# A change to a kernel

A Trainium2 kernel in raw Bass for eight cores. Each change is traced through the code before it is run; then its result is given, and at the end why.

## The inputs

From the reference program:

~~~python
kernel_name = 'mk_vit_tower_d2_tok_img1024_r4_b74220'
~~~

The reference program's inputs, by name, type and shape, before any split over the cores:

~~~text
x: float32 [16, 3, 96, 96]
L0_tok_W1: float32 [768, 256]
L0_tok_b1: float32 [256]
L0_tok_W2: float32 [256, 256]
L0_tok_b2: float32 [256]
L0_attn_qkv_w: float32 [256, 768]
L0_attn_qkv_b: float32 [768]
L0_attn_out_w: float32 [256, 256]
L0_attn_out_b: float32 [256]
L0_attn_w1: float32 [256, 1024]
L0_attn_b1: float32 [1024]
L0_attn_w2: float32 [1024, 256]
L0_attn_b2: float32 [256]
L0_attn_g1: float32 [256]
L0_attn_be1: float32 [256]
L0_attn_g2: float32 [256]
L0_attn_be2: float32 [256]
L0_ffn_shared_up: float32 [2, 128, 256]
L0_ffn_shared_down: float32 [2, 256, 128]
L0_ffn_routed_up: float32 [16, 128, 256]
L0_ffn_routed_down: float32 [16, 256, 128]
L0_ffn_router_w: float32 [16, 256]
L1_attn_Wq: float32 [256, 256]
L1_attn_bq: float32 [256]
L1_attn_Wk: float32 [256, 256]
L1_attn_bk: float32 [256]
L1_attn_Wv: float32 [256, 256]
L1_attn_bv: float32 [256]
L1_attn_Wo: float32 [256, 256]
L1_attn_bo: float32 [256]
L1_ffn_in_proj_w: float32 [4, 768, 256]
L1_ffn_in_proj_b: float32 [4, 768]
L1_ffn_out_proj_w: float32 [4, 256, 256]
L1_ffn_out_proj_b: float32 [4, 256]
L1_ffn_ln1_w: float32 [4, 256]
L1_ffn_ln1_b: float32 [4, 256]
L1_ffn_lin1_w: float32 [4, 1024, 256]
L1_ffn_lin1_b: float32 [4, 1024]
L1_ffn_lin2_w: float32 [4, 256, 1024]
L1_ffn_lin2_b: float32 [4, 256]
L1_ffn_ln2_w: float32 [4, 256]
L1_ffn_ln2_b: float32 [4, 256]
L1_ffn_gate_w: float32 [4, 256]
L1_ffn_gate_b: float32 [4]
~~~

## The kernel

This version passes the check below. Parts that the changes do not touch are left out, as marked.

~~~python
from contextlib import ExitStack
import numpy as np
import concourse.bass as bass
from concourse import mybir
F32 = mybir.dt.float32
ALU = mybir.AluOpType
ACT = mybir.ActivationFunctionType
AX = mybir.AxisListType
P = 128
CORES = 8
IMAGES = 16
IMG = IMAGES // CORES
TOK = 36
T = IMG * TOK
D = 256
C = D // P
HEADS = 16
HD = D // HEADS
PATCH = 768
KP = PATCH // P
FF = 1024
FB = FF // P
W1_PARTS = 3
KW = KP // W1_PARTS
BANK = 512
SHARED, ROUTED, TOPK = 2, 16, 4
MOE = SHARED + ROUTED
EXPERTS, TOP2 = 4, 2
LN_EPS = 1e-5
ATTN_EPS = 1e-6
ROW = 64
PADDED = TOK + ROW
HC = P // HD
HB = HC // 2
STACKS = [3, 3, 3, 3, 2, 2]
STACK = max(STACKS)
STACK_AT = [sum(STACKS[:g]) for g in range(len(STACKS))]
PER_BANK = BANK // P
UP_GROUPS = [(e, min(PER_BANK, MOE - e)) for e in range(0, MOE, PER_BANK)]
WARM = {"load": 4, "norm0": 1, "norm1": 4, "norm2": 6, "heads": 8, "rest": 5, "pieces": 1, "rows": 2, "back": 2,
        "norm4": 8}
def softmax_order():
    return [c * HC + b * HB + s for b in range(2) for c in range(C) for s in range(HB)]
def bias_columns():
    names = [("tok_b1", C), ("g1", C), ("be1", C), ("g2", C), ("be2", C)]
    for e in range(EXPERTS):
        names += [(f"e{e}_bq", C), (f"e{e}_bk", C), (f"e{e}_bv", C), (f"e{e}_b1", FB),
                  (f"e{e}_g1", C), (f"e{e}_be1", C)]
    at, out = 0, {}
    for name, n in names:
        out[name] = (at, n)
        at += n
    return out, at
ROWS = {"tok_b2": D, "l0_qkv_b": 3 * D, "l0_out_b": D, "l0_b1": FF, "l0_b2": D, "l1_qkv_b": 3 * D, "l1_out_b": D,
        "gate_b": EXPERTS}
def row_places():
    at, out = 0, {}
    for name, n in ROWS.items():
        out[name] = slice(at, at + n)
        at += n
    return out, at
# ... lines 62 to 70 left out
    at, source, place = 0, {}, {}
# ... lines 72 to 74 left out
    last = f"e{EXPERTS - 1}_qkv"
# ... lines 76 to 80 left out
HALF = HEADS // 2
FIRST = P // 2
REST = T - FIRST
QUERIES = HALF + 1
PARTS = 2
KEY_SHARE, VALUE_SHARE = 3, 2
PART = HALF // PARTS
MIXED = PART * TOK * HD // D
PIECES = D // HD
MIX_ROWS = IMG * 2 * MIXED
assert PART * TOK * HD == MIXED * D
assert REST * HEADS == P
K_IDENT = 0
K_BLOCK = K_IDENT + P
K_HALF = K_BLOCK + P + HC
K_STACK = K_HALF + HB
K_IMAGE = K_STACK + D
K_FIRST = K_IMAGE + IMG
K_ROLE = K_FIRST + ROUTED
K_SHAPE = K_ROLE + HEADS
# ... lines 101 to 113 left out
def build_tower(nc, patches, weights, biases, rows, residuals, router, gate, be2, constants, out):
# ... lines 115 to 117 left out
    with ExitStack() as ctx:
        def sb(name, shape):
            return ctx.enter_context(nc.sbuf_tensor(name, shape, F32))
        def sem(name):
            return ctx.enter_context(nc.semaphore(name))
        a_bank = [ctx.enter_context(nc.psum_tensor(f"a_bank{i}", [P, BANK], F32)) for i in range(3)]
        s_bank = ctx.enter_context(nc.psum_tensor("s_bank", [P, 2, BANK], F32))
        a_bank += [s_bank[:, 0], s_bank[:, 1]]
        f_bank = [ctx.enter_context(nc.psum_tensor(f"f_bank{i}", [P, BANK], F32)) for i in range(3)]
        w = sb("w", [P, held])
        kc = sb("kc", [P, K_SHAPE])
        bias = sb("bias", [P, nbias])
# ... lines 130 to 142 left out
        minus_half = sb("minus_half", [T, 1])
        rstd = sb("rstd", [T, 2])
        xt = sb("xt", [P, C, T])
        ut = sb("ut", [T, FF])
        hid = sb("hid", [P, FB, T])
        qk = sb("qk", [T, 2 * D])
        den = sb("den", [PADDED, HEADS])
# ... lines 150 to 212 left out
        qt = sb("qt", [P, C, PADDED])
        mx = sb("mx", [PADDED, HEADS])
        on = sb("on", [PADDED, D])
        ot = sb("ot", [P, C, T])
        x1 = sb("x1", [P, C, T])
# ... lines 218 to 224 left out
        norm_centred, norm_ready, norm_ready_act = sem("norm_centred"), sem("norm_ready"), sem("norm_ready_act")
        norm_t_full, norm_t_ready = sem("norm_t_full"), sem("norm_t_ready")
        sum_full = sem("sum_full")
        up_full, up_copied, up_t_full, hid_ready = sem("up_full"), sem("up_copied"), sem("up_t_full"), sem("hid_ready")
        var_ready, rstd_ready = sem("var_ready"), sem("rstd_ready")
        residual_ready = sem("residual_ready")
        half_set, dve_step = sem("half_set"), sem("dve_step")
# ... lines 232 to 251 left out
            sem(n) for n in ("means_ready", "logits_full", "gate_in", "gate_exp", "gate_ready"))
        gate_t_full, gate_t_ready, base_full, base_ready = (
            sem(n) for n in ("gate_t_full", "gate_t_ready", "base_full", "base_ready"))
        first_k_full, first_k_copied = sem("first_k_full"), sem("first_k_copied")
        eqk_full, eqk_copied, ev_full, ev_ready = (sem(n) for n in ("eqk_full", "eqk_copied", "ev_full", "ev_ready"))
        ev_copied, ev_dma = sem("ev_copied"), sem("ev_dma")
        eqk_t_full, q_ready, k_ready = sem("eqk_t_full"), sem("q_ready"), sem("k_ready")
        scores_full, scores_in, exp_ready, p_t_full, p_t_ready = (
            sem(n) for n in ("scores_full", "scores_in", "exp_ready", "p_t_full", "p_t_ready"))
        o_full, o_ready, o_t_full, o_t_ready = (sem(n) for n in ("o_full", "o_ready", "o_t_full", "o_t_ready"))
        attn_full, z1_ready, z1_t_full, x1_ready, x1_b_ready = (
            sem(n) for n in ("attn_full", "z1_ready", "z1_t_full", "x1_ready", "x1_b_ready"))
        eup_full, eup_copied, eup_t_full, relu_act, relu_dve = (
            sem(n) for n in ("eup_full", "eup_copied", "eup_t_full", "relu_act", "relu_dve"))
        gain2_gated, ffn_full, ffn_taken, ffn_centred, acc_ready, out_dma = (
            sem(n) for n in ("gain2_gated", "ffn_full", "ffn_taken", "ffn_centred", "acc_ready", "out_dma"))
        block = ctx.enter_context(nc.Block())
        def weight(name, k, n, cols):
            at = place[name].start + k * n
            return w[:, at + cols.start:at + cols.stop]
        def bc(name, c):
            at = bcol[name][0] + c
            return bias[:, at:at + 1]
        def ident(r, n):
            return kc[r.start:r.stop, K_IDENT + r.start:K_IDENT + r.start + n]
        def qk_banks(e):
            return (f_bank[1], f_bank[0], f_bank[2]) if e == 1 else (a_bank[0], a_bank[1], a_bank[3])
        def up_banks(e):
            if e + 1 < EXPERTS:
                return f_bank[0:2], (f_bank[2], f_bank[0])
            return (a_bank[0], a_bank[2]), (f_bank[2], a_bank[1])
        rows_of = [slice(ROW * i, ROW * i + TOK) for i in range(IMG)]
        toks_of = [slice(TOK * i, TOK * (i + 1)) for i in range(IMG)]
        tokens = slice(0, T)
# ... lines 286 to 288 left out
            def more(self, s, by=1):
                self.n[s.name] = self.n.get(s.name, 0) + by
                self.eng.wait_ge(s, self.n[s.name])
# ... lines 292 to 385 left out
        def _(pe):
            t = Tally(pe)
            def wait_weight(name):
                pe.wait_ge(w_dma[name], 16)
            def project(o, lhs, name, n, cols, kn=C, start=True, stop=True):
                for k in range(kn):
                    last = nc.tensor.matmul(o, lhs[:, k], weight(name, k, n, cols),
                                            start=start and k == 0, stop=stop and k == kn - 1)
                return last
            def transpose_tokens(o, src, n=C):
                for c in range(n):
                    last = nc.tensor.transpose(o[:, T * c:T * (c + 1)], src[:, P * c:P * (c + 1)], ident(tokens, T))
                return last
            def stay_warm(o, wait):
                for _ in range(WARM[wait]):
                    nc.tensor.matmul(o[:, 0:P], zeros[:], zeros[:], start=True, stop=True)
            def add_bias(o, name, cols=slice(None)):
                return nc.tensor.matmul(o, first_row[:, 0:o.shape[0]], row[:, rowat[name]][:, cols], start=True, stop=False)
            def add_residual(o, src, start=False):
                t.more(residual_ready)
                nc.tensor.matmul(o, ident(tokens, T), src, start=start, stop=False)
            def norm_transposed():
                for c in range(C):
                    t.more([norm_ready, norm_ready_act][c])
                    nc.tensor.transpose([a_bank[1], a_bank[3]][c][:, 0:T], z[:, P * c:P * (c + 1)], ident(tokens, T)
                                        ).then_inc(norm_t_full, 1)
# ... lines 412 to 458 left out
                    last = nc.tensor.matmul(f_bank[0][ROW * i:ROW * i + n, (P + HC) * c:(P + HC) * (c + 1)],
                                            xt[:, c, TOK * i:TOK * i + n], kv[:, c, i], start=True, stop=True)
            last.then_inc(y_full, 1)
            add_bias(up_bank[0][0:T, :], "l0_b1", slice(0, BANK))
            pe.wait_ge(y_ready, 1)
            for c in range(C):
                last = nc.tensor.transpose(a_bank[1][:, PADDED * c:PADDED * (c + 1)], y[:, P * c:P * (c + 1)],
                                           ident(slice(0, PADDED), PADDED))
            last.then_inc(y_t_full, 1)
            wait_weight("l0_out")
            pe.wait_ge(y_t_ready, IMG)
            project(total, xt, "l0_out", D, slice(0, D), start=False).then_inc(sum_full, 1)
            add_bias(up_bank[1][0:T, :], "l0_b1", slice(BANK, FF))
            stay_warm(f_bank[2], "norm1")
            norm_transposed()
            pe.wait_ge(residual_ready, 2)
            add_bias(total, "l0_b2")
            wait_weight("l0_up")
            t.more(norm_t_ready, C)
            def ffn_up(b, k):
                last = nc.tensor.matmul(up_bank[b][0:T, :], xt[:, k], weight("l0_up", k, FF, slice(BANK * b, BANK * (b + 1))),
                                        start=False, stop=k == C - 1)
                if k == C - 1:
                    last.then_inc(up_full, 1)
            def ffn_transpose(b):
                pe.wait_ge(up_copied, b + 1)
                transpose_tokens([f_bank[2], f_bank[0]][b], ut[:, BANK * b:], FB // 2).then_inc(up_t_full, 1)
            def ffn_down(first, stop):
                for k in range(first, stop):
                    pe.wait_ge(hid_ready, k // (FB // 2) + 1)
                    last = nc.tensor.matmul(total, hid[:, k], weight("l0_down", k, D, slice(0, D)),
                                            start=False, stop=k == FB - 1)
                return last
            for k in range(C):
                ffn_up(0, k)
            ffn_up(1, 0)
            ffn_transpose(0)
            ffn_up(1, 1)
            add_residual(total, h[:])
            wait_weight("l0_down")
            ffn_down(0, 2)
            ffn_transpose(1)
            ffn_down(2, FB).then_inc(sum_full, 1)
            stay_warm(f_bank[0], "norm2")
            norm_transposed()
            add_residual(total, h[:], start=True)
# ... lines 505 to 594 left out
            pe.wait_ge(mix_ready, PARTS)
            project(total, xt, "l1_out", D, slice(0, D), start=False).then_inc(sum_full, 1)
            stay_warm(f_bank[0], "norm4")
            norm_transposed()
            t.more(norm_t_ready, C)
            def project_qk(e):
                wait_weight(f"e{e}_qkv")
                project(qk_banks(e)[0][0:T, :], xt, f"e{e}_qkv", 3 * D, slice(0, 2 * D)).then_inc(eqk_full, 1)
            def project_first_v(i):
                pe.wait_ge(stacked, 1)
                for k in range(C):
                    last = nc.tensor.matmul(a_bank[2][0:STACK * TOK, D * i:D * (i + 1)],
                                            xt3[:, IMG * k + i].rearrange("p s t -> p (s t)"),
                                            weight("e0_qkv", k, 3 * D, slice(2 * D, 3 * D)),
                                            start=k == 0, stop=k == C - 1)
                if i == IMG - 1:
                    last.then_inc(ev_full, 1)
            def project_v(e):
                project(a_bank[2][0:T, 0:D], xt, f"e{e}_qkv", 3 * D, slice(2 * D, 3 * D)).then_inc(ev_full, 1)
            def transpose_qk(e):
                pe.wait_ge(eqk_copied, e + 1)
                _, q_t, k_t = qk_banks(e)
                transpose_tokens(k_t, qk[:, D:]).then_inc(eqk_t_full, 1)
                transpose_tokens(q_t, qk).then_inc(eqk_t_full, 1)
            def scores(e):
                if e == 0:
                    pe.wait_ge(pads_zero, 2)
                else:
                    pe.wait_ge(attn_taken, e)
                pe.wait_ge(k_ready, C * (e + 1))
                for c in range(C):
                    pe.wait_ge(q_ready, C * e + c + 1)
                    for i in range(IMG):
                        for b in range(2):
                            r = slice(P // 2 * b, P // 2 * (b + 1))
                            last = nc.tensor.matmul(s_bank[ROW * i:ROW * (i + 1), b, HB * TOK * c:HB * TOK * (c + 1)],
                                                    qt[r, c, TOK * i:TOK * i + ROW], kx[r, c, :, toks_of[i]],
                                                    start=True, stop=True)
                            if c == C - 1 and i == IMG - 1:
                                last.then_inc(scores_full, 1)
            def transpose_probs(e):
                pe.wait_ge(exp_ready, e + 1)
                for g, n in enumerate(STACKS):
                    o = a_bank[g // 4][0:n * TOK, PADDED * (g % 4):PADDED * (g % 4 + 1)]
                    last = nc.tensor.transpose(o, ex[:, STACK_AT[g]:STACK_AT[g] + n].rearrange("p n k -> p (n k)"),
                                               ident(slice(0, PADDED), PADDED))
                    if g in (3, len(STACKS) - 1):
                        last.then_inc(p_t_full, 1)
            def probs_values(e):
                pe.wait_ge(ev_ready, e + 1)
                if e == 1:
                    pe.wait_ge(base_ready, 1)
                for g, n in enumerate(STACKS):
                    if g in (0, 4):
                        pe.wait_ge(p_t_ready, 2 * e + g // 4 + 1)
                    f = slice(HD * STACK_AT[g], HD * (STACK_AT[g] + n))
                    for i in range(IMG):
                        last = nc.tensor.matmul(a_bank[2][rows_of[i], f], pt[0:n * TOK, g, rows_of[i]],
                                                v_stack[0:n * TOK, i, f], start=True, stop=True)
                last.then_inc(o_full, 1)
            def transpose_out(e):
                pe.wait_ge(o_ready, IMG * (e + 1))
                for c in range(C):
                    last = nc.tensor.transpose(a_bank[3][:, PADDED * c:PADDED * (c + 1)], on[:, P * c:P * (c + 1)],
                                               ident(slice(0, PADDED), PADDED))
                last.then_inc(o_t_full, 1)
            def project_out(e):
                wait_weight(f"e{e}_out")
                o, last = a_bank[4][0:T, 0:D], e == EXPERTS - 1
                if last:
                    nc.tensor.matmul(o, ident(tokens, T), x_ob[:, e], start=True, stop=False)
                for k in range(C):
                    pe.wait_ge(o_t_ready, C * e + k + 1)
                    product = nc.tensor.matmul(o, ot[:, k], weight(f"e{e}_out", k, D, slice(0, D)),
                                               start=k == 0 and not last, stop=k == C - 1)
                product.then_inc(attn_full, 1)
            def transpose_z1(e):
                pe.wait_ge(z1_ready, e + 1)
                transpose_tokens(f_bank[2], z).then_inc(z1_t_full, 1)
            def up(e, b, first=0, stop=C):
                wait_weight(f"e{e}_up")
                if b and 0 < e < EXPERTS - 1:
                    pe.wait_ge(ffn_taken, e)
                for k in range(first, stop):
                    pe.wait_ge(x1_ready, C * e + k + 1)
                    product = nc.tensor.matmul(up_banks(e)[0][b][0:T, :], x1[:, k],
                                               weight(f"e{e}_up", k, FF, slice(BANK * b, BANK * (b + 1))),
                                               start=k == 0, stop=k == C - 1)
                if stop == C:
                    product.then_inc(eup_full, 1)
            def transpose_up(e, b):
                pe.wait_ge(eup_copied, 2 * e + b + 1)
                transpose_tokens(up_banks(e)[1][b], ut[:, BANK * b:], FB // 2).then_inc(eup_t_full, 1)
            def down(e, first, stop):
                wait_weight(f"e{e}_down")
                o, last = f_bank[1][0:T, 0:D], e == EXPERTS - 1
                for k in range(first, stop):
                    pe.wait_ge([relu_dve, relu_act][k // (FB // 2)], FB // 2 * e + k % (FB // 2) + 1)
                    product = nc.tensor.matmul(o, hid[:, k], weight(f"e{e}_down", k, D, slice(0, D)),
                                               start=k == 0 and not last, stop=k == FB - 1)
                if stop == FB:
                    product.then_inc(ffn_full, 1)
            def finish_attention(n, e):
                if n + 1 < EXPERTS:
                    down(e, 0, 3)
                    transpose_out(n)
                    if n + 2 < EXPERTS:
                        project_qk(n + 2)
                    else:
                        project_v(n + 1)
                    project_out(n)
                    if n + 2 < EXPERTS:
                        project_v(n + 1)
                    transpose_qk(n + 1)
                    down(e, 3, FB)
                    transpose_z1(n)
                    scores(n + 1)
                else:
                    down(e, 0, 2)
                    transpose_out(n)
                    project_out(n)
                    down(e, 2, FB - 1)
                    transpose_z1(n)
                    down(e, FB - 1, FB)
            wait_weight("e0_qkv")
            project(f_bank[2][0:T, 0:D], xt, "e0_qkv", 3 * D, slice(D, 2 * D)).then_inc(first_k_full, 1)
            project(qk_banks(0)[0][0:T, 0:D], xt, "e0_qkv", 3 * D, slice(0, D)).then_inc(eqk_full, 1)
            pe.wait_ge(first_k_copied, 1)
            transpose_tokens(qk_banks(0)[2], qk[:, D:]).then_inc(eqk_t_full, 1)
            add_bias(f_bank[0][0:T, 0:EXPERTS], "gate_b")
            pe.wait_ge(means_ready, 1)
            for c in range(C):
                last = nc.tensor.matmul(f_bank[0][0:T, 0:EXPERTS], xm_t[:, c].rearrange("p i t -> p (i t)"), gt[:, c],
                                        start=False, stop=c == C - 1)
            last.then_inc(logits_full, 1)
            pe.wait_ge(eqk_copied, 1)
            transpose_tokens(qk_banks(0)[1], qk).then_inc(eqk_t_full, 1)
            project_first_v(0)
            scores(0)
            project_first_v(1)
            project_qk(1)
            transpose_probs(0)
            probs_values(0)
            pe.wait_ge(gate_in, 1)
            transpose_qk(1)
            transpose_out(0)
            project_v(1)
            project_out(0)
            project_qk(2)
            scores(1)
            transpose_z1(0)
            pe.wait_ge(ev_copied, 1)
# ... lines 747 to 749 left out
            for e in range(EXPERTS):
                n = e + 1
                up(e, 0)
                if e == 0:
                    pe.wait_ge(eqk_copied, 3)
                    pe.wait_ge(gate_ready, 1)
                    nc.tensor.transpose(a_bank[0][0:EXPERTS, 0:T], gw[:], ident(tokens, T)).then_inc(gate_t_full, 1)
                if n < EXPERTS:
                    up(e, 1)
                    if e == 0:
                        pe.wait_ge(gate_t_ready, 1)
                        nc.tensor.matmul(base, gw_t[:], be2_rows[:], start=False, stop=True).then_inc(base_full, 1)
                    transpose_probs(n)
                    transpose_up(e, 0)
                    transpose_up(e, 1)
                    probs_values(n)
                    finish_attention(n, e)
                else:
                    up(e, 1, 0, 1)
                    transpose_up(e, 0)
                    up(e, 1, 1, C)
                    pe.wait_ge(x1_b_ready, e + 1)
                    nc.tensor.matmul(f_bank[1][0:T, 0:D], ident(tokens, T), x1_b, start=True, stop=False)
                    down(e, 0, 1)
                    transpose_up(e, 1)
                    down(e, 1, FB)
        @block.scalar
        def _(act_e):
            t = Tally(act_e)
# ... lines 779 to 785 left out
            def features(o, c):
                return o[:, T * c:T * (c + 1)]
# ... lines 788 to 791 left out
            def norm_taken(g=None, b=None):
                scale_chunk()
                t.more(norm_t_full)
                if g:
                    a.activation(xt[:, 0], features(a_bank[1], 0), ACT.Identity, scale=bc(g, 0), bias=bc(b, 0)
                                 ).then_inc(norm_t_ready, 1)
                else:
                    a.activation(xt[:, 0], features(a_bank[1], 0), ACT.Copy).then_inc(norm_t_ready, 1)
                t.more(norm_t_full)
# ... lines 801 to 818 left out
            nc.scalar.preload_act_table_set("gelu_and_others")
            for b in range(2):
                act_e.wait_ge(up_full, b + 1)
                a.activation(ut[:, BANK * b:BANK * (b + 1)], [f_bank[1], a_bank[0]][b][0:T, :], ACT.Copy
                             ).then_inc(up_copied, 1)
                act_e.wait_ge(up_t_full, b + 1)
                f = slice(FB // 2 * b, FB // 2 * (b + 1))
                a.activation(hid[:, f].rearrange("p f t -> p (f t)"), [f_bank[2], f_bank[0]][b][:, 0:FB // 2 * T], ACT.Gelu
                             ).then_inc(hid_ready, 1)
            norm_taken()
            nc.scalar.preload_act_table_set("exp_and_others")
            act_e.wait_ge(router_in, 1)
            a.activation(probs[:], a_bank[3][0:T, 0:ROUTED], ACT.Exp, bias=lim[:, 0:1]).then_inc(router_exp, 1)
            moe_bank = [f_bank[0], f_bank[1], f_bank[2], a_bank[4], a_bank[0]]
            for g, (e, n) in enumerate(UP_GROUPS):
# ... lines 834 to 882 left out
            rows_taken(1)
            norm_taken()
            def queries(e):
                act_e.wait_ge(eqk_t_full, 2 * e + 2)
                if e == 0:
                    act_e.wait_ge(pads_zero, 2)
                for c in range(C):
                    a.activation(qt[:, c, 0:T], features(qk_banks(e)[1], c), ACT.Identity, bias=bc(f"e{e}_bq", c)
                                 ).then_inc(q_ready, 1)
            def exponentials(e):
                act_e.wait_ge(scores_in, e + 1)
                a.activation(ex[:], ex[:], ACT.Exp, scale=HD ** -0.5).then_inc(exp_ready, 1)
# ... lines 895 to 902 left out
            def outputs_t(e):
                act_e.wait_ge(o_t_full, e + 1)
                for c in range(C):
                    o_t = a_bank[3][:, PADDED * c:PADDED * c + ROW * IMG].rearrange("p (i r) -> p i r", r=ROW)[:, :, 0:TOK]
                    a.activation(ot[:, c].rearrange("p (i t) -> p i t", t=TOK), o_t, ACT.Identity,
                                 bias=bc(f"e{e}_bv", c)).then_inc(o_t_ready, 1)
            def affine1(e):
                act_e.wait_ge(z1_t_full, e + 1)
                for c in range(C):
                    a.activation(x1[:, c], features(f_bank[2], c), ACT.Identity, scale=bc(f"e{e}_g1", c),
                                 bias=bc(f"e{e}_be1", c)).then_inc(x1_ready, 1)
            def copy_qk(e):
                act_e.wait_ge(eqk_full, e + 1)
                act_e.wait_ge(eqk_t_full, 2 * e)
                a.activation(qk[:], qk_banks(e)[0][0:T, :], ACT.Copy).then_inc(eqk_copied, 1)
            def copy_v(e):
                act_e.wait_ge(ev_full, e + 1)
                if e > 1:
                    act_e.wait_ge(ev_dma, 16 * IMG * STACK * (e - 1))
                a.activation(v_tok, a_bank[2][0:T, 0:D], ACT.Copy).then_inc(ev_copied, 1)
            def up_copy(e, b):
                act_e.wait_ge(eup_full, 2 * e + b + 1)
                a.activation(ut[:, BANK * b:BANK * (b + 1)], up_banks(e)[0][b][0:T, :], ACT.Copy
                             ).then_inc(eup_copied, 1)
            def relus(e):
                act_e.wait_ge(eup_t_full, 2 * e + 2)
                for j in range(FB // 2):
                    a.activation(hid[:, FB // 2 + j], features(up_banks(e)[1][1], j), ACT.Relu, bias=bc(f"e{e}_b1", FB // 2 + j)
                                 ).then_inc(relu_act, 1)
            def finish_attention(n):
                outputs_t(n)
                if n + 1 < EXPERTS:
                    copy_v(n + 1)
                    queries(n + 1)
                if n + 2 < EXPERTS:
                    copy_qk(n + 2)
                affine1(n)
            act_e.wait_ge(eqk_full, 1)
            a.activation(qk[:, 0:D], qk_banks(0)[0][0:T, 0:D], ACT.Copy).then_inc(eqk_copied, 1)
            queries(0)
            exponentials(0)
            probs_t(0)
            copy_qk(1)
            act_e.wait_ge(gate_in, 1)
            a.activation(gw[:], gw[:], ACT.Exp).then_inc(gate_exp, 1)
            act_e.wait_ge(scores_full, 2)
            queries(1)
            outputs_t(0)
            copy_v(1)
            affine1(0)
            copy_qk(2)
            for e in range(EXPERTS):
                n = e + 1
                if n < EXPERTS:
                    exponentials(n)
                up_copy(e, 0)
                if e == 0:
                    act_e.wait_ge(gate_t_full, 1)
                    a.activation(gw_t[:], a_bank[0][0:EXPERTS, 0:T], ACT.Copy).then_inc(gate_t_ready, 1)
                up_copy(e, 1)
                if e == 0:
                    act_e.wait_ge(base_full, 1)
                    a.activation(acc[:], a_bank[2][0:T, 0:D], ACT.Copy).then_inc(base_ready, 1)
                if n < EXPERTS:
                    probs_t(n)
# ... lines 968 to 971 left out
        def _(dve):
# ... lines 973 to 991 left out
            def norm_taken(g=None, b=None):
                t.more(norm_t_full, C)
                if g:
                    v.tensor_scalar(xt[:, 1], a_bank[3][:, 0:T], bc(g, 1), bc(b, 1), ALU.mult, ALU.add
                                    ).then_inc(norm_t_ready, 1)
                else:
                    v.tensor_copy(xt[:, 1], a_bank[3][:, 0:T]).then_inc(norm_t_ready, 1)
# ... lines 999 to 1141 left out
            def values(e):
# ... lines 1143 to 1150 left out
                v.tensor_tensor(v_stack[:], copies,
                                kc[0:m, K_STACK:K_IMAGE].unsqueeze(1).to_broadcast([m, IMG, D]), ALU.mult
                                ).then_inc(ev_ready, 1)
            def keys(e):
                dve.wait_ge(eqk_t_full, 2 * e + 1)
                for c in range(C):
                    kt = qk_banks(e)[2][:, T * c:T * (c + 1)]
                    v.scalar_tensor_tensor(kx[:, c], kt.unsqueeze(1).to_broadcast([P, HB, T]), bc(f"e{e}_bk", c),
                                           kc[:, K_HALF:K_STACK].unsqueeze(2).to_broadcast([P, HB, T]),
                                           ALU.add, ALU.mult).then_inc(k_ready, 1)
            def shift_scores(e):
                dve.wait_ge(scores_full, 2 * (e + 1))
# ... lines 1163 to 1176 left out
                                    a_bank[2][r, 0:D].rearrange("p (n d) -> p n d", d=HD),
                                    mx[r].unsqueeze(2).to_broadcast([TOK, HEADS, HD]), ALU.mult).then_inc(o_ready, 1)
            def relus(e):
                dve.wait_ge(eup_t_full, 2 * e + 1)
                for j in range(FB // 2):
                    v.tensor_scalar(hid[:, j], up_banks(e)[1][0][:, T * j:T * (j + 1)], bc(f"e{e}_b1", j),
                                    0.0, ALU.add, ALU.max).then_inc(relu_dve, 1)
            def norms(n, e=None):
                if n < EXPERTS:
# ... lines 1186 to 1217 left out
                v.scalar_tensor_tensor(acc[:], xe[:], rstd[:, 1:2], acc[:], ALU.mult, ALU.add).then_inc(acc_ready, 1)
            dve.wait_ge(pads_zero, 2)
            v.memset(lg[:], -3e38)
            dve.wait_ge(first_k_full, 1)
            v.tensor_copy(qk[:, D:], f_bank[2][0:T, 0:D]).then_inc(first_k_copied, 1)
            keys(0)
            shift_scores(0)
            values(0)
# ... lines 1226 to 1255 left out
def head_columns(order):
    return np.concatenate([np.arange(HD * n, HD * (n + 1)) for n in order])
def kernel(**inputs):
# ... lines 1259 to 1272 left out
    w["l1_qkv"] = np.concatenate([a[f"L1_attn_W{n}"].T for n in "qkv"], axis=1)
    w["l1_out"] = a["L1_attn_Wo"].T
    vectors = {"tok_b1": a["L0_tok_b1"], "g1": a["L0_attn_g1"], "be1": a["L0_attn_be1"],
               "g2": a["L0_attn_g2"], "be2": a["L0_attn_be2"]}
    for e in range(EXPERTS):
        f = {n: a[f"L1_ffn_{n}"][e] for n in ("in_proj_w", "in_proj_b", "out_proj_w", "out_proj_b", "lin1_w", "lin1_b",
                                              "lin2_w", "lin2_b", "ln1_w", "ln1_b")}
# ... lines 1280 to 1285 left out
    source, _, _, _ = weight_pieces()
    bcol, _ = bias_columns()
    row = {"tok_b2": a["L0_tok_b2"], "l0_qkv_b": a["L0_attn_qkv_b"], "l0_out_b": a["L0_attn_out_b"],
           "l0_b1": a["L0_attn_b1"], "l0_b2": a["L0_attn_b2"],
           "l1_qkv_b": np.concatenate([a["L1_attn_bq"], a["L1_attn_bk"], a["L1_attn_bv"]]),
           "l1_out_b": a["L1_attn_bo"], "gate_b": a["L1_ffn_gate_b"]}
    shared = {
# ... lines 1293 to 1304 left out
    args = [nc.dram_tensor(k, v.shape, mybir.dt.from_np(v.dtype), kind="ExternalInput").ap() for k, v in maps[0].items()]
    out = nc.dram_tensor("out", (T, D), F32, kind="ExternalOutput").ap()
# ... lines 1307 to 1311 left out
~~~

## The check

Each version is built for the chip and then run in the instruction-level simulator with its race detector on. The run must end, and the outputs must be finite and agree with the reference within bounds. A version can fail by a data race, a semaphore race, a deadlock, NaN or inf, wrong values, a read of memory that it has not written, or a refusal by the build. The simulator fills memory that was never written with NaN and refuses most reads of bytes that still belong to an earlier tile.

## Change 1, to the kernel above

~~~diff
--- before.py
+++ after.py
@@ -37,12 +37,13 @@
 STACK_AT = [sum(STACKS[:g]) for g in range(len(STACKS))]
 PER_BANK = BANK // P
 UP_GROUPS = [(e, min(PER_BANK, MOE - e)) for e in range(0, MOE, PER_BANK)]
+TILE = 64
 WARM = {"load": 4, "norm0": 1, "norm1": 4, "norm2": 6, "heads": 8, "rest": 5, "pieces": 1, "rows": 2, "back": 2,
         "norm4": 8}
 def softmax_order():
     return [c * HC + b * HB + s for b in range(2) for c in range(C) for s in range(HB)]
 def bias_columns():
-    names = [("tok_b1", C), ("g1", C), ("be1", C), ("g2", C), ("be2", C)]
+    names = [("tok_b1", C), ("g1", C), ("be1", C), ("g2", C), ("be2", C), ("l0_b1", FB)]
     for e in range(EXPERTS):
         names += [(f"e{e}_bq", C), (f"e{e}_bk", C), (f"e{e}_bv", C), (f"e{e}_b1", FB),
                   (f"e{e}_g1", C), (f"e{e}_be1", C)]
@@ -51,7 +52,7 @@
         out[name] = (at, n)
         at += n
     return out, at
-ROWS = {"tok_b2": D, "l0_qkv_b": 3 * D, "l0_out_b": D, "l0_b1": FF, "l0_b2": D, "l1_qkv_b": 3 * D, "l1_out_b": D,
+ROWS = {"tok_b2": D, "l0_qkv_b": 3 * D, "l0_out_b": D, "l0_b2": D, "l1_qkv_b": 3 * D, "l1_out_b": D,
         "gate_b": EXPERTS}
 def row_places():
     at, out = 0, {}
@@ -143,7 +144,6 @@
         minus_half = sb("minus_half", [T, 1])
         rstd = sb("rstd", [T, 2])
         xt = sb("xt", [P, C, T])
-        ut = sb("ut", [T, FF])
         hid = sb("hid", [P, FB, T])
         qk = sb("qk", [T, 2 * D])
         den = sb("den", [PADDED, HEADS])
@@ -225,7 +225,7 @@
         norm_centred, norm_ready, norm_ready_act = sem("norm_centred"), sem("norm_ready"), sem("norm_ready_act")
         norm_t_full, norm_t_ready = sem("norm_t_full"), sem("norm_t_ready")
         sum_full = sem("sum_full")
-        up_full, up_copied, up_t_full, hid_ready = sem("up_full"), sem("up_copied"), sem("up_t_full"), sem("hid_ready")
+        up_full, hid_ready = sem("up_full"), sem("hid_ready")
         var_ready, rstd_ready = sem("var_ready"), sem("rstd_ready")
         residual_ready = sem("residual_ready")
         half_set, dve_step = sem("half_set"), sem("dve_step")
@@ -252,17 +252,15 @@
             sem(n) for n in ("means_ready", "logits_full", "gate_in", "gate_exp", "gate_ready"))
         gate_t_full, gate_t_ready, base_full, base_ready = (
             sem(n) for n in ("gate_t_full", "gate_t_ready", "base_full", "base_ready"))
-        first_k_full, first_k_copied = sem("first_k_full"), sem("first_k_copied")
-        eqk_full, eqk_copied, ev_full, ev_ready = (sem(n) for n in ("eqk_full", "eqk_copied", "ev_full", "ev_ready"))
+        ev_full, ev_ready = sem("ev_full"), sem("ev_ready")
         ev_copied, ev_dma = sem("ev_copied"), sem("ev_dma")
-        eqk_t_full, q_ready, k_ready = sem("eqk_t_full"), sem("q_ready"), sem("k_ready")
+        k_full, q_full, q_ready, k_ready = sem("k_full"), sem("q_full"), sem("q_ready"), sem("k_ready")
         scores_full, scores_in, exp_ready, p_t_full, p_t_ready = (
             sem(n) for n in ("scores_full", "scores_in", "exp_ready", "p_t_full", "p_t_ready"))
         o_full, o_ready, o_t_full, o_t_ready = (sem(n) for n in ("o_full", "o_ready", "o_t_full", "o_t_ready"))
         attn_full, z1_ready, z1_t_full, x1_ready, x1_b_ready = (
             sem(n) for n in ("attn_full", "z1_ready", "z1_t_full", "x1_ready", "x1_b_ready"))
-        eup_full, eup_copied, eup_t_full, relu_act, relu_dve = (
-            sem(n) for n in ("eup_full", "eup_copied", "eup_t_full", "relu_act", "relu_dve"))
+        eup_full, relu_act, relu_dve = (sem(n) for n in ("eup_full", "relu_act", "relu_dve"))
         gain2_gated, ffn_full, ffn_taken, ffn_centred, acc_ready, out_dma = (
             sem(n) for n in ("gain2_gated", "ffn_full", "ffn_taken", "ffn_centred", "acc_ready", "out_dma"))
         block = ctx.enter_context(nc.Block())
@@ -274,12 +272,11 @@
             return bias[:, at:at + 1]
         def ident(r, n):
             return kc[r.start:r.stop, K_IDENT + r.start:K_IDENT + r.start + n]
-        def qk_banks(e):
-            return (f_bank[1], f_bank[0], f_bank[2]) if e == 1 else (a_bank[0], a_bank[1], a_bank[3])
-        def up_banks(e):
-            if e + 1 < EXPERTS:
-                return f_bank[0:2], (f_bank[2], f_bank[0])
-            return (a_bank[0], a_bank[2]), (f_bank[2], a_bank[1])
+        def q_bank(e):
+            return f_bank[0] if e == 1 else a_bank[1]
+        def k_bank(e):
+            return f_bank[2] if e == 1 else a_bank[3]
+        eup_bank = [f_bank[0], f_bank[2]]
         rows_of = [slice(ROW * i, ROW * i + TOK) for i in range(IMG)]
         toks_of = [slice(TOK * i, TOK * (i + 1)) for i in range(IMG)]
         tokens = slice(0, T)
@@ -392,6 +389,14 @@
                     last = nc.tensor.matmul(o, lhs[:, k], weight(name, k, n, cols),
                                             start=start and k == 0, stop=stop and k == kn - 1)
                 return last
+            def project_transposed(o, rhs, name, n, first, blocks):
+                for j in range(blocks):
+                    for k in range(C):
+                        for s in range(0, P, TILE):
+                            at = first + P * j + s
+                            last = nc.tensor.matmul(o[s:s + TILE, T * j:T * (j + 1)], weight(name, k, n, slice(at, at + TILE)),
+                                                    rhs[:, k], start=k == 0, stop=k == C - 1)
+                return last
             def transpose_tokens(o, src, n=C):
                 for c in range(n):
                     last = nc.tensor.transpose(o[:, T * c:T * (c + 1)], src[:, P * c:P * (c + 1)], ident(tokens, T))
@@ -459,7 +464,6 @@
                     last = nc.tensor.matmul(f_bank[0][ROW * i:ROW * i + n, (P + HC) * c:(P + HC) * (c + 1)],
                                             xt[:, c, TOK * i:TOK * i + n], kv[:, c, i], start=True, stop=True)
             last.then_inc(y_full, 1)
-            add_bias(up_bank[0][0:T, :], "l0_b1", slice(0, BANK))
             pe.wait_ge(y_ready, 1)
             for c in range(C):
                 last = nc.tensor.transpose(a_bank[1][:, PADDED * c:PADDED * (c + 1)], y[:, P * c:P * (c + 1)],
@@ -468,37 +472,21 @@
             wait_weight("l0_out")
             pe.wait_ge(y_t_ready, IMG)
             project(total, xt, "l0_out", D, slice(0, D), start=False).then_inc(sum_full, 1)
-            add_bias(up_bank[1][0:T, :], "l0_b1", slice(BANK, FF))
             stay_warm(f_bank[2], "norm1")
             norm_transposed()
             pe.wait_ge(residual_ready, 2)
             add_bias(total, "l0_b2")
             wait_weight("l0_up")
             t.more(norm_t_ready, C)
-            def ffn_up(b, k):
-                last = nc.tensor.matmul(up_bank[b][0:T, :], xt[:, k], weight("l0_up", k, FF, slice(BANK * b, BANK * (b + 1))),
-                                        start=False, stop=k == C - 1)
-                if k == C - 1:
-                    last.then_inc(up_full, 1)
-            def ffn_transpose(b):
-                pe.wait_ge(up_copied, b + 1)
-                transpose_tokens([f_bank[2], f_bank[0]][b], ut[:, BANK * b:], FB // 2).then_inc(up_t_full, 1)
-            def ffn_down(first, stop):
-                for k in range(first, stop):
-                    pe.wait_ge(hid_ready, k // (FB // 2) + 1)
-                    last = nc.tensor.matmul(total, hid[:, k], weight("l0_down", k, D, slice(0, D)),
-                                            start=False, stop=k == FB - 1)
-                return last
-            for k in range(C):
-                ffn_up(0, k)
-            ffn_up(1, 0)
-            ffn_transpose(0)
-            ffn_up(1, 1)
+            for b in range(2):
+                project_transposed(up_bank[b], xt, "l0_up", FF, BANK * b, FB // 2).then_inc(up_full, 1)
             add_residual(total, h[:])
             wait_weight("l0_down")
-            ffn_down(0, 2)
-            ffn_transpose(1)
-            ffn_down(2, FB).then_inc(sum_full, 1)
+            for k in range(FB):
+                pe.wait_ge(hid_ready, k + 1)
+                last = nc.tensor.matmul(total, hid[:, k], weight("l0_down", k, D, slice(0, D)),
+                                        start=False, stop=k == FB - 1)
+            last.then_inc(sum_full, 1)
             stay_warm(f_bank[0], "norm2")
             norm_transposed()
             add_residual(total, h[:], start=True)
@@ -597,9 +585,12 @@
             stay_warm(f_bank[0], "norm4")
             norm_transposed()
             t.more(norm_t_ready, C)
-            def project_qk(e):
+            def project_k(e):
                 wait_weight(f"e{e}_qkv")
-                project(qk_banks(e)[0][0:T, :], xt, f"e{e}_qkv", 3 * D, slice(0, 2 * D)).then_inc(eqk_full, 1)
+                project_transposed(k_bank(e), xt, f"e{e}_qkv", 3 * D, D, C).then_inc(k_full, 1)
+            def project_q(e):
+                wait_weight(f"e{e}_qkv")
+                project_transposed(q_bank(e), xt, f"e{e}_qkv", 3 * D, 0, C).then_inc(q_full, 1)
             def project_first_v(i):
                 pe.wait_ge(stacked, 1)
                 for k in range(C):
@@ -611,11 +602,6 @@
                     last.then_inc(ev_full, 1)
             def project_v(e):
                 project(a_bank[2][0:T, 0:D], xt, f"e{e}_qkv", 3 * D, slice(2 * D, 3 * D)).then_inc(ev_full, 1)
-            def transpose_qk(e):
-                pe.wait_ge(eqk_copied, e + 1)
-                _, q_t, k_t = qk_banks(e)
-                transpose_tokens(k_t, qk[:, D:]).then_inc(eqk_t_full, 1)
-                transpose_tokens(q_t, qk).then_inc(eqk_t_full, 1)
             def scores(e):
                 if e == 0:
                     pe.wait_ge(pads_zero, 2)
@@ -671,23 +657,15 @@
             def transpose_z1(e):
                 pe.wait_ge(z1_ready, e + 1)
                 transpose_tokens(f_bank[2], z).then_inc(z1_t_full, 1)
-            def up(e, b, first=0, stop=C):
+            def up(e, b):
                 wait_weight(f"e{e}_up")
-                if b and 0 < e < EXPERTS - 1:
-                    pe.wait_ge(ffn_taken, e)
-                for k in range(first, stop):
-                    pe.wait_ge(x1_ready, C * e + k + 1)
-                    product = nc.tensor.matmul(up_banks(e)[0][b][0:T, :], x1[:, k],
-                                               weight(f"e{e}_up", k, FF, slice(BANK * b, BANK * (b + 1))),
-                                               start=k == 0, stop=k == C - 1)
-                if stop == C:
-                    product.then_inc(eup_full, 1)
-            def transpose_up(e, b):
-                pe.wait_ge(eup_copied, 2 * e + b + 1)
-                transpose_tokens(up_banks(e)[1][b], ut[:, BANK * b:], FB // 2).then_inc(eup_t_full, 1)
+                pe.wait_ge(x1_ready, C * (e + 1))
+                project_transposed(eup_bank[b], x1, f"e{e}_up", FF, BANK * b, FB // 2).then_inc(eup_full, 1)
             def down(e, first, stop):
                 wait_weight(f"e{e}_down")
                 o, last = f_bank[1][0:T, 0:D], e == EXPERTS - 1
+                if e and first == 0 and not last:
+                    pe.wait_ge(ffn_taken, e)
                 for k in range(first, stop):
                     pe.wait_ge([relu_dve, relu_act][k // (FB // 2)], FB // 2 * e + k % (FB // 2) + 1)
                     product = nc.tensor.matmul(o, hid[:, k], weight(f"e{e}_down", k, D, slice(0, D)),
@@ -698,14 +676,10 @@
                 if n + 1 < EXPERTS:
                     down(e, 0, 3)
                     transpose_out(n)
-                    if n + 2 < EXPERTS:
-                        project_qk(n + 2)
-                    else:
-                        project_v(n + 1)
+                    project_q(n + 1)
+                    project_v(n + 1)
                     project_out(n)
-                    if n + 2 < EXPERTS:
-                        project_v(n + 1)
-                    transpose_qk(n + 1)
+                    project_k(n + 1)
                     down(e, 3, FB)
                     transpose_z1(n)
                     scores(n + 1)
@@ -716,31 +690,25 @@
                     down(e, 2, FB - 1)
                     transpose_z1(n)
                     down(e, FB - 1, FB)
-            wait_weight("e0_qkv")
-            project(f_bank[2][0:T, 0:D], xt, "e0_qkv", 3 * D, slice(D, 2 * D)).then_inc(first_k_full, 1)
-            project(qk_banks(0)[0][0:T, 0:D], xt, "e0_qkv", 3 * D, slice(0, D)).then_inc(eqk_full, 1)
-            pe.wait_ge(first_k_copied, 1)
-            transpose_tokens(qk_banks(0)[2], qk[:, D:]).then_inc(eqk_t_full, 1)
+            project_k(0)
+            project_q(0)
             add_bias(f_bank[0][0:T, 0:EXPERTS], "gate_b")
             pe.wait_ge(means_ready, 1)
             for c in range(C):
                 last = nc.tensor.matmul(f_bank[0][0:T, 0:EXPERTS], xm_t[:, c].rearrange("p i t -> p (i t)"), gt[:, c],
                                         start=False, stop=c == C - 1)
             last.then_inc(logits_full, 1)
-            pe.wait_ge(eqk_copied, 1)
-            transpose_tokens(qk_banks(0)[1], qk).then_inc(eqk_t_full, 1)
             project_first_v(0)
             scores(0)
             project_first_v(1)
-            project_qk(1)
+            project_k(1)
             transpose_probs(0)
             probs_values(0)
             pe.wait_ge(gate_in, 1)
-            transpose_qk(1)
+            project_q(1)
             transpose_out(0)
             project_v(1)
             project_out(0)
-            project_qk(2)
             scores(1)
             transpose_z1(0)
             pe.wait_ge(ev_copied, 1)
@@ -751,7 +719,6 @@
                 n = e + 1
                 up(e, 0)
                 if e == 0:
-                    pe.wait_ge(eqk_copied, 3)
                     pe.wait_ge(gate_ready, 1)
                     nc.tensor.transpose(a_bank[0][0:EXPERTS, 0:T], gw[:], ident(tokens, T)).then_inc(gate_t_full, 1)
                 if n < EXPERTS:
@@ -760,19 +727,14 @@
                         pe.wait_ge(gate_t_ready, 1)
                         nc.tensor.matmul(base, gw_t[:], be2_rows[:], start=False, stop=True).then_inc(base_full, 1)
                     transpose_probs(n)
-                    transpose_up(e, 0)
-                    transpose_up(e, 1)
                     probs_values(n)
                     finish_attention(n, e)
                 else:
-                    up(e, 1, 0, 1)
-                    transpose_up(e, 0)
-                    up(e, 1, 1, C)
+                    up(e, 1)
                     pe.wait_ge(x1_b_ready, e + 1)
+                    pe.wait_ge(ffn_taken, e)
                     nc.tensor.matmul(f_bank[1][0:T, 0:D], ident(tokens, T), x1_b, start=True, stop=False)
-                    down(e, 0, 1)
-                    transpose_up(e, 1)
-                    down(e, 1, FB)
+                    down(e, 0, FB)
         @block.scalar
         def _(act_e):
             t = Tally(act_e)
@@ -819,12 +781,10 @@
             nc.scalar.preload_act_table_set("gelu_and_others")
             for b in range(2):
                 act_e.wait_ge(up_full, b + 1)
-                a.activation(ut[:, BANK * b:BANK * (b + 1)], [f_bank[1], a_bank[0]][b][0:T, :], ACT.Copy
-                             ).then_inc(up_copied, 1)
-                act_e.wait_ge(up_t_full, b + 1)
-                f = slice(FB // 2 * b, FB // 2 * (b + 1))
-                a.activation(hid[:, f].rearrange("p f t -> p (f t)"), [f_bank[2], f_bank[0]][b][:, 0:FB // 2 * T], ACT.Gelu
-                             ).then_inc(hid_ready, 1)
+                for j in range(FB // 2):
+                    k = FB // 2 * b + j
+                    a.activation(hid[:, k], features([f_bank[1], a_bank[0]][b], j), ACT.Gelu, bias=bc("l0_b1", k)
+                                 ).then_inc(hid_ready, 1)
             norm_taken()
             nc.scalar.preload_act_table_set("exp_and_others")
             act_e.wait_ge(router_in, 1)
@@ -883,11 +843,11 @@
             rows_taken(1)
             norm_taken()
             def queries(e):
-                act_e.wait_ge(eqk_t_full, 2 * e + 2)
+                act_e.wait_ge(q_full, e + 1)
                 if e == 0:
                     act_e.wait_ge(pads_zero, 2)
                 for c in range(C):
-                    a.activation(qt[:, c, 0:T], features(qk_banks(e)[1], c), ACT.Identity, bias=bc(f"e{e}_bq", c)
+                    a.activation(qt[:, c, 0:T], features(q_bank(e), c), ACT.Identity, bias=bc(f"e{e}_bq", c)
                                  ).then_inc(q_ready, 1)
             def exponentials(e):
                 act_e.wait_ge(scores_in, e + 1)
@@ -911,38 +871,25 @@
                 for c in range(C):
                     a.activation(x1[:, c], features(f_bank[2], c), ACT.Identity, scale=bc(f"e{e}_g1", c),
                                  bias=bc(f"e{e}_be1", c)).then_inc(x1_ready, 1)
-            def copy_qk(e):
-                act_e.wait_ge(eqk_full, e + 1)
-                act_e.wait_ge(eqk_t_full, 2 * e)
-                a.activation(qk[:], qk_banks(e)[0][0:T, :], ACT.Copy).then_inc(eqk_copied, 1)
             def copy_v(e):
                 act_e.wait_ge(ev_full, e + 1)
                 if e > 1:
                     act_e.wait_ge(ev_dma, 16 * IMG * STACK * (e - 1))
                 a.activation(v_tok, a_bank[2][0:T, 0:D], ACT.Copy).then_inc(ev_copied, 1)
-            def up_copy(e, b):
-                act_e.wait_ge(eup_full, 2 * e + b + 1)
-                a.activation(ut[:, BANK * b:BANK * (b + 1)], up_banks(e)[0][b][0:T, :], ACT.Copy
-                             ).then_inc(eup_copied, 1)
             def relus(e):
-                act_e.wait_ge(eup_t_full, 2 * e + 2)
+                act_e.wait_ge(eup_full, 2 * e + 2)
                 for j in range(FB // 2):
-                    a.activation(hid[:, FB // 2 + j], features(up_banks(e)[1][1], j), ACT.Relu, bias=bc(f"e{e}_b1", FB // 2 + j)
+                    a.activation(hid[:, FB // 2 + j], features(eup_bank[1], j), ACT.Relu, bias=bc(f"e{e}_b1", FB // 2 + j)
                                  ).then_inc(relu_act, 1)
             def finish_attention(n):
                 outputs_t(n)
                 if n + 1 < EXPERTS:
                     copy_v(n + 1)
                     queries(n + 1)
-                if n + 2 < EXPERTS:
-                    copy_qk(n + 2)
                 affine1(n)
-            act_e.wait_ge(eqk_full, 1)
-            a.activation(qk[:, 0:D], qk_banks(0)[0][0:T, 0:D], ACT.Copy).then_inc(eqk_copied, 1)
             queries(0)
             exponentials(0)
             probs_t(0)
-            copy_qk(1)
             act_e.wait_ge(gate_in, 1)
             a.activation(gw[:], gw[:], ACT.Exp).then_inc(gate_exp, 1)
             act_e.wait_ge(scores_full, 2)
@@ -950,16 +897,13 @@
             outputs_t(0)
             copy_v(1)
             affine1(0)
-            copy_qk(2)
             for e in range(EXPERTS):
                 n = e + 1
                 if n < EXPERTS:
                     exponentials(n)
-                up_copy(e, 0)
                 if e == 0:
                     act_e.wait_ge(gate_t_full, 1)
                     a.activation(gw_t[:], a_bank[0][0:EXPERTS, 0:T], ACT.Copy).then_inc(gate_t_ready, 1)
-                up_copy(e, 1)
                 if e == 0:
                     act_e.wait_ge(base_full, 1)
                     a.activation(acc[:], a_bank[2][0:T, 0:D], ACT.Copy).then_inc(base_ready, 1)
@@ -1152,9 +1096,9 @@
                                 kc[0:m, K_STACK:K_IMAGE].unsqueeze(1).to_broadcast([m, IMG, D]), ALU.mult
                                 ).then_inc(ev_ready, 1)
             def keys(e):
-                dve.wait_ge(eqk_t_full, 2 * e + 1)
+                dve.wait_ge(k_full, e + 1)
                 for c in range(C):
-                    kt = qk_banks(e)[2][:, T * c:T * (c + 1)]
+                    kt = k_bank(e)[:, T * c:T * (c + 1)]
                     v.scalar_tensor_tensor(kx[:, c], kt.unsqueeze(1).to_broadcast([P, HB, T]), bc(f"e{e}_bk", c),
                                            kc[:, K_HALF:K_STACK].unsqueeze(2).to_broadcast([P, HB, T]),
                                            ALU.add, ALU.mult).then_inc(k_ready, 1)
@@ -1177,9 +1121,9 @@
                                     a_bank[2][r, 0:D].rearrange("p (n d) -> p n d", d=HD),
                                     mx[r].unsqueeze(2).to_broadcast([TOK, HEADS, HD]), ALU.mult).then_inc(o_ready, 1)
             def relus(e):
-                dve.wait_ge(eup_t_full, 2 * e + 1)
+                dve.wait_ge(eup_full, 2 * e + 1)
                 for j in range(FB // 2):
-                    v.tensor_scalar(hid[:, j], up_banks(e)[1][0][:, T * j:T * (j + 1)], bc(f"e{e}_b1", j),
+                    v.tensor_scalar(hid[:, j], eup_bank[0][:, T * j:T * (j + 1)], bc(f"e{e}_b1", j),
                                     0.0, ALU.add, ALU.max).then_inc(relu_dve, 1)
             def norms(n, e=None):
                 if n < EXPERTS:
@@ -1218,8 +1162,6 @@
                 v.scalar_tensor_tensor(acc[:], xe[:], rstd[:, 1:2], acc[:], ALU.mult, ALU.add).then_inc(acc_ready, 1)
             dve.wait_ge(pads_zero, 2)
             v.memset(lg[:], -3e38)
-            dve.wait_ge(first_k_full, 1)
-            v.tensor_copy(qk[:, D:], f_bank[2][0:T, 0:D]).then_inc(first_k_copied, 1)
             keys(0)
             shift_scores(0)
             values(0)
@@ -1273,7 +1215,7 @@
     w["l1_qkv"] = np.concatenate([a[f"L1_attn_W{n}"].T for n in "qkv"], axis=1)
     w["l1_out"] = a["L1_attn_Wo"].T
     vectors = {"tok_b1": a["L0_tok_b1"], "g1": a["L0_attn_g1"], "be1": a["L0_attn_be1"],
-               "g2": a["L0_attn_g2"], "be2": a["L0_attn_be2"]}
+               "g2": a["L0_attn_g2"], "be2": a["L0_attn_be2"], "l0_b1": a["L0_attn_b1"]}
     for e in range(EXPERTS):
         f = {n: a[f"L1_ffn_{n}"][e] for n in ("in_proj_w", "in_proj_b", "out_proj_w", "out_proj_b", "lin1_w", "lin1_b",
                                               "lin2_w", "lin2_b", "ln1_w", "ln1_b")}
@@ -1286,7 +1228,7 @@
     source, _, _, _ = weight_pieces()
     bcol, _ = bias_columns()
     row = {"tok_b2": a["L0_tok_b2"], "l0_qkv_b": a["L0_attn_qkv_b"], "l0_out_b": a["L0_attn_out_b"],
-           "l0_b1": a["L0_attn_b1"], "l0_b2": a["L0_attn_b2"],
+           "l0_b2": a["L0_attn_b2"],
            "l1_qkv_b": np.concatenate([a["L1_attn_bq"], a["L1_attn_bk"], a["L1_attn_bv"]]),
            "l1_out_b": a["L1_attn_bo"], "gate_b": a["L1_ffn_gate_b"]}
     shared = {
~~~

### Trace

1. Hunks in order.
 - `TILE = 64`; `l0_b1` moves from `ROWS` to the bias columns (8 of them).
 - SBUF `ut` and its copy and transpose semaphores go; `k_full` and `q_full` replace the `eqk_*` family.
 - `q_bank`/`k_bank` give f_bank[0]/f_bank[2] for e=1, else a_bank[1]/a_bank[3]; `eup_bank` is f_bank[0], f_bank[2].
 - New `project_transposed`: weights stationary, tokens moving, 64-column output tiles.
 - Layer-0 FFN: direct Gelu with bias, `hid_ready` counted to 8.
 - Expert q, k and up projections lose copies and transposes; `down` and the last expert gain `ffn_taken` waits; `project_q`, `project_v`, `project_k` are reordered in `finish_attention`.
 - Waits in `queries`, `keys` and both `relus` change; the host adds `l0_b1` to `vectors`.

2. Shapes in `project_transposed`. T=72. The output is `o[s:s+64, 72j:72j+72]` with s=0 or 64, the stationary operand 128×64, the moving operand `rhs[:, k]` 128×72. Four blocks take 288 of 512 fp32, two take 144: one bank. Weight columns: for k, `at` runs 256, 320, 384, 448; for up b=1, 512 to 960. All lie inside n.

3. Does an interleaved `start` erase a partial sum? Order for j=0: (k0,s0 start), (k0,s64 start), (k1,s0), (k1,s64). Per the Trainium skill's PSUM page, `first_mm` clears the bank only on the quadrants written: s=0 owns quadrants 0–1, s=64 owns 2–3. The k1 adds therefore find their bits set. The j=1 start clears bits over block 0, but that data is finished and stays. The sums are right. One increment on the final matmul covers the rest, since that skill's TensorE page gives matmuls completing in program order.

4. Layer-0 FFN banks. `up_bank` is f_bank[1], a_bank[0], as ACT's list shows. PE now writes them only after `norm_t_ready`, later than the removed `add_bias`. ACT waits `up_full` b+1 and issues four Gelus; f_bank[1] is read while PE fills a_bank[0], a different bank. `hid[:, k]` is [128,72] and its bias is `bc("l0_b1", k)`. PE waits `hid_ready` k+1, from 1 to 8, and eight increments exist. The bias packing on the host is left out; the name and length agree (1024 = 8×128).

5. Expert 0 start. `project_k(0)` writes a_bank[3], `project_q(0)` a_bank[1]; both held the norm transposes, released by `t.more(norm_t_ready, C)`. a_bank[3] is `s_bank[:, 0]`. Does `scores(0)` overwrite k while DVE reads it? It waits `k_ready` 2 and both `q_ready` values, so no. `transpose_probs(0)` writes a_bank[1] after the same `q_ready` waits.

6. Expert 1. `project_k(1)` writes f_bank[2], which the old code also wrote freely here for the first k. `keys(1)` overwrites `kx` on `k_full` 2, incremented after `scores(0)` in PE order, so the readers are done. `project_q(1)` writes f_bank[0], where the gate logits sat, after `pe.wait_ge(gate_in, 1)`, exactly as the old transpose into that bank did. `queries(1)` overwrites `qt` behind `scores_full` 2. Then `scores(1)` waits `k_ready` 4 and `q_ready` 4, which frees f_bank[2] for `transpose_z1(0)` and f_bank[0] for `up(0,0)`. `up(0,1)` into f_bank[2] needs `affine1(0)` done: `x1_ready` 2 is waited.

7. The removed `eqk_copied` 3 wait before the gate transpose into a_bank[0]. The last reader there is `probs_t(0)`; `probs_values(0)` waited `p_t_ready`. `copy_qk(2)` no longer exists, so the wait had nothing left to guard.

8. `finish_attention(1, 0)` on PE: `project_q(2)` writes a_bank[1], whose p_t contents were released by `p_t_ready` in `probs_values(1)`. `project_v(2)` writes a_bank[2] after `o_ready` in `transpose_out`. `project_k(2)` writes a_bank[3], holding the transposed output; `project_out(1)` has waited `o_t_ready` 4. ACT runs `outputs_t`, `copy_v`, `queries`, `affine1`, and PE delivers `o_t_full`, `q_full`, `ev_full` without needing anything later from ACT. No cycle. `keys` still gets its signal after `project_out`, as before.

9. f_bank reuse around the up projection. `relus(e)` on ACT now reads f_bank[2] (formerly f_bank[0], for the last expert a_bank[1]). For n=1 and 2, `down(e, 3, FB)` waits `relu_act` 4e+4 before `transpose_z1(n)` writes f_bank[2]. For n=3, however, PE runs `down(2, 2, FB - 1)`, reaching only `relu_act` 11, then `transpose_z1(3)` into f_bank[2], with the wait for 12 coming later. Can ACT's fourth relu still be reading?

10. ACT's loop tail is left out, but its order can be fixed from printed lines. Were `finish_attention(n)` ahead of `relus(e)`, then `affine1(1)` would wait `z1_t_full`, which PE gives only after `down(0, 3, FB)`, needing `relu_act`: the passing version would hang. Hence `relus(e)` precedes `finish_attention(n)`, so `relus(2)` precedes `outputs_t(3)`. `project_out(3)` waits `o_t_ready` 8 before `transpose_z1(3)`. The TensorE page calls ACT strict FIFO; the fourth relu precedes both output activations there, and their completions reach PE. `z1_ready` 4 further follows `attn_full`. The chain orders the overwrite.

11. `hid` reuse: `relus(e+1)` starts on `eup_full` 2e+3 or 2e+4, and `up(e+1, 0)` is issued after all of `down(e)`; `hid` is free. f_bank[0] for `up(e+1, 0)` follows `relu_dve` 4e+4 in `down(e)`. `x1` is rewritten only after `z1_t_full`, behind `up`.

12. f_bank[1] and `ffn_taken`. `down(1, 0, 3)` waits 1, `down(2, 0, 2)` waits 2: the waits once in `up(e, 1)`, now later. The last expert newly waits 3. The increment sits in left-out lines of `norms`. By then `up(3,0)` and `up(3,1)` have been issued, so DVE's `relus(3)` can run whichever comes first. In the passing code f_bank[1] was rewritten after `x1_b_ready` 4, so that sum is read beforehand; the third increment itself is not printed. Nothing printed withholds it.

13. Operands and space: Gelu and Relu read PSUM on ACT with [P,1] SBUF biases; DVE reads one PSUM tensor. Removing `ut` and the 1024-wide row outweighs eight bias columns. Printed uses of removed names are gone.

14. Weighing: no certain fault. The riskiest access is `transpose_z1(3)` into f_bank[2], closed by `pe.wait_ge(o_t_ready, C * e + k + 1)`; the unseen third `ffn_taken` increment leaves some doubt about a hang. The forecast is a pass.

Verdict before the run: it passes the check (chance of passing: 83 in 100).

### Result

The version passed the check. It also gave the right result on a Trainium2 chip.

## Why change 1 passed

A near version failed with a data race:

~~~text
RaceCondition: Single-core race (core 0)
READ(w) without proper synchronization with prior op WRITE(w) that updates e2_qkv_dma to 16, but this READ only waited on e2_qkv_dma >= 0. The prior op is SDMA packets on HWDGE queue of SP (qSPDynamicHW) engines 0,1,2,3,4,5,6,7,8,9,10,11,12,13,14,15 (#33 on engine 0).
Prior Instruction I-85 :  SP DMACopy out=[dt.float32@w_set+31744:[[37888, 128], [1, 1536]]] in=[dt.float32@in_weights_set+31744:[[44032, 128], [1, 1536]]] queue=qSPDynamicHW mode=Copy oob_is_err=True cce_op=AluOpType.bypass single_packet=False ant_dge_precooked=True  update:S[e2_qkv_dma]+=16
[cut]
~~~

From that version to this one:

~~~diff
--- before.py
+++ after.py
@@ -590,4 +590,5 @@
                 project_transposed(k_bank(e), xt, f"e{e}_qkv", 3 * D, D, C).then_inc(k_full, 1)
             def project_q(e):
+                wait_weight(f"e{e}_qkv")
                 project_transposed(q_bank(e), xt, f"e{e}_qkv", 3 * D, 0, C).then_inc(q_full, 1)
             def project_first_v(i):
~~~

The riskiest point is the first PE read of expert 2's weights. For experts 1 to 3 the change splits `project_qk(e)` into `project_k` and `project_q`, beside the `project_v` that was there already. Experts 0 and 1 run `project_k` before `project_q`, so the wait in `project_k` covers both. `finish_attention(1, 0)` instead issues `project_q(2)`, then `project_v(2)`, then `project_k(2)`; expert 3 has the same order. `project_v` contains no wait, so `wait_weight(f"e{e}_qkv")` inside `project_q`, which is `pe.wait_ge(w_dma[name], 16)`, must stand ahead of all three.

The near version lacked exactly that line. Its message names a READ of `w` that only waited on `e2_qkv_dma >= 0`, against I-85, an SP DMA of 1536 columns that adds 16 to `e2_qkv_dma`. That width is C × 3 × D = 2 × 768. The printed part of the message gives no reading instruction; by PE order it is likely the first matmul of `project_q(2)`. It names expert 2, the first whose q comes before its k. In the kernel before the change, `project_qk(e)` held the wait and came first for experts 1 to 3; expert 0 had its own `wait_weight("e0_qkv")` ahead of its projections.

The deciding rule is in the DMA page: data has landed only once the full 16 has arrived. The message reports a read that waited for 0. The near version on a chip: not run.

The trace in hindsight. Steps 9 and 10 carried the forecast: the late fourth relu of expert 2 against `transpose_z1(3)`, closed by `o_t_ready` 8. The recounts agree: `relu_act` 11 after `down(2, 2, FB - 1)`, 12 only afterwards. But step 8 tested the new order `project_q(2)`, `project_v(2)`, `project_k(2)` for banks and for a cycle with ACT, and never asked which call waits for `e2_qkv`; the line that the near version lacked went unexamined. Step 10 infers the left-out ACT tail from the passing code. Step 12 rests on left-out lines of `norms`: the result settles that the third `ffn_taken` increment arrives.

To carry over. When one projection is split into several calls and reordered, find for each expert which call first reads the weights, and check that PE waits, in this call or ahead of it, for that weight's DMA semaphore to reach 16.
